# A change to a kernel

A Trainium2 kernel in raw Bass. Each change is traced through the code before it is run; then its result is given, and at the end why.

## The inputs

The reference program's inputs, by name, type and shape:

~~~text
x: float32 [8, 56, 128]
ctx_1024: float32 [8, 1500, 128]
g_xattn: float32 [1]
g_ffn: float32 [1]
L0_xattn_w_q: float32 [128, 1024]
L0_xattn_w_k: float32 [128, 1024]
L0_xattn_w_v: float32 [128, 1024]
L0_xattn_w_o: float32 [1024, 128]
L0_ffn_router_w: float32 [128, 14]
L0_ffn_rms_w: float32 [14, 128]
L0_ffn_w1: float32 [14, 128, 256]
L0_ffn_w2: float32 [14, 256, 128]
L0_ffn_rms_w_s: float32 [2, 128]
L0_ffn_w1_s: float32 [2, 128, 256]
L0_ffn_w2_s: float32 [2, 256, 128]
~~~

## The kernel

This version passes the check below. Parts that the changes do not touch are left out, as marked.

~~~python
from contextlib import ExitStack
# ... lines 2 to 7 stand in the diff
AX = mybir.AxisListType
B, Q, D = 8, 56, 128
KEYS = 1500
HEADS, HEAD = 16, 64
INNER = HEADS * HEAD
ROUTED, SHARED, HIDDEN = 14, 2, 256
EXPERTS = ROUTED + SHARED
TOKENS = B * Q
P = 128
PAIRS = B // 2
ROWS = 2 * Q
SLOT = 64
BANK = 512
KC = 12
KP = KEYS // KC
# ... lines 23 to 26 left out
LN_EPS = 1e-5
RMS_EPS = 1.1920929e-07
# ... lines 29 to 33 left out
RING_JOBS = (
    ["wkT0", "wkT1", "wqT0", "wqT1", "ctxT"]
    + [f"A{g}" for g in range(GROUPS)]
    + [f"K{s}" for s in range(4)] + ["xnT"] + [f"K{s}" for s in range(4, HEADS)]
    + ["wvT0", "wvT1"] + [f"M{g}" for g in range(GROUPS)]
)
for _t in range(PAIRS):
# ... lines 41 to 46 stand in the diff
G_BATCH_STEPS = 1 + HEADS * G_HEAD_STEPS
ACT_JOBS = [j for n, j in enumerate(RING_JOBS) if j[0] in "PC" or (n % 2 == 0 and j != "xnT")]
DVE_JOBS = [j for j in RING_JOBS if j not in ACT_JOBS]
def build(nc, A, out):
    ctx = ExitStack()
    with ctx:
        def sb(name, shape, dt=FP32):
            return ctx.enter_context(nc.sbuf_tensor(name, shape, dt))
        def pb(name, shape, dt=FP32):
            return ctx.enter_context(nc.psum_tensor(name, shape, dt))
        def sem(name):
# ... lines 58 to 64 stand in the diff
        wvT = wkT
        A_T = sb("A_T", [P, HEADS, D])
        M = sb("M", [P, HEADS, D])
        x_rows = sb("x_rows", [ROWS, PAIRS, D])
        xn_rows = sb("xn_rows", [ROWS, PAIRS, D])
        xnT = sb("xnT", [P, B, SLOT])
        ctx_head = sb("ctx_head", [Q, B, D])
# ... lines 72 to 78 left out
        hidden = [hidden_slots[:, s, :, :] for s in range(2)]
        square_junk = hidden_slots[:, :, :, :].rearrange("p s c n -> p (s c n)")
        ident = sb("ident", [P, P])
# ... lines 82 to 86 left out
        ln_stats = sb("ln_stats", [ROWS, PAIRS, 6])
        ln_mv = sb("ln_mv", [ROWS, PAIRS, 2])
        ln_var = sb("ln_var", [ROWS, PAIRS])
        ln_rstd = sb("ln_rstd", [ROWS, PAIRS])
        minus_half = sb("minus_half", [ROWS, PAIRS])
        gate_col = sb("gate_col", [P, 2])
        tanh_col = sb("tanh_col", [P, 2])
# ... lines 94 to 97 left out
        guard_ok = sb("guard_ok", [1, 1], INT32)
        x1 = sb("x1", [ROWS, PAIRS, D])
        router_w = sb("router_w", [P, ROUTED])
        rms_rows = sb("rms_rows", [EXPERTS, D])
# ... lines 102 to 114 stand in the diff
        rank = sb("rank", [ROWS, PAIRS, ROUTED])
        hit = [sb(f"hit{i}", [ROWS, PAIRS, ROUTED]) for i in range(2)]
        tie = [sb(f"tie{i}", [ROWS, PAIRS, ROUTED]) for i in range(2)]
        pick = [sb(f"pick{i}", [ROWS, PAIRS, ROUTED]) for i in range(2)]
        rest = sb("rest", [ROWS, PAIRS, ROUTED])
        chosen = sb("chosen", [ROWS, PAIRS, ROUTED])
# ... lines 121 to 123 left out
        exp_sum = sb("exp_sum", [ROWS, PAIRS])
        top_sum = sb("top_sum", [ROWS, PAIRS])
        gate_den = sb("gate_den", [ROWS, PAIRS])
# ... lines 127 to 133 stand in the diff
        prob_space = probs[:, :, :, :].rearrange("p s h k -> p (s h k)")
        mix_space = mixT[:, :, :].rearrange("p h n -> p (h n)")
        g_ctx = lay(key_space, 0, KP, KC * D).rearrange("p (c d) -> p c d", c=KC)
# ... lines 137 to 143 left out
        g_acc = lay(prob_space, 384, Q, D)
        attn_all = lay(mix_space, 0, ROWS, PAIRS * D).rearrange("p (t d) -> p t d", t=PAIRS)
# ... lines 146 to 148 left out
        g_attn_dram = nc.dram_tensor("g_attn_dram", [TOKENS, D], FP32, kind="Internal").ap()
        ring = pb("ring", [P, RING_BANKS, BANK])
# ... lines 151 to 156 stand in the diff
            ring_filled act_drained dve_drained vector_steps
# ... lines 158 to 166 stand in the diff
            g_stored g_loaded g_x1_ready""".split()
        S = {n: sem(n) for n in names}
        ctx_loaded = [sem(f"ctx_loaded{b}") for b in range(B)]
        def bank_of(job):
            return RING_JOBS.index(job) % RING_BANKS
        def evacuated(job):
            if job in ACT_JOBS:
                return S["act_drained"], ACT_JOBS.index(job) + 1
            return S["dve_drained"], DVE_JOBS.index(job) + 1
        def wait_bank_free(pe, job):
            n = RING_JOBS.index(job)
            if n >= RING_BANKS:
                pe.wait_ge(*evacuated(RING_JOBS[n - RING_BANKS]))
        def wait_filled(eng, job):
            eng.wait_ge(S["ring_filled"], RING_JOBS.index(job) + 1)
        def bank(job, cols=BANK, rows=P):
            return ring[0:rows, bank_of(job), 0:cols]
        def evacuation(job):
            kind = job.rstrip("0123456789.")
            if kind in ("wkT", "wqT", "wvT"):
                dst = {"wkT": wkT, "wqT": wqT, "wvT": wvT}[kind]
# ... lines 188 to 193 left out
            if kind in "AM":
                g = int(job[1:])
                dst = {"A": A_T, "M": M}[kind]
# ... lines 197 to 203 left out
            bb, half = int(job.split(".")[1]), int(job.split(".")[2])
            return (mixT[:, 8 * half:8 * half + 8, bb * Q:bb * Q + Q],
                    bank(job, 8 * Q).rearrange("p (h q) -> p h q", h=8))
        block = ctx.enter_context(nc.Block())
        @block.sync
# ... lines 209 to 217 stand in the diff
                    .then_inc(ctx_loaded[b], 16)
            sp.dma_start(w1[:, 0:SHARED, :], A["L0_ffn_w1_s"].rearrange("e p f -> p e f"))\
                .then_inc(S["w1_loaded"], 16)
            sp.dma_start(w2[:, 0:SHARED, :, :],
                         A["L0_ffn_w2_s"].rearrange("e (c p) n -> p e c n", p=P))\
                .then_inc(S["w2_loaded"], 16)
            sp.dma_start(w1[:, SHARED:EXPERTS, :], A["L0_ffn_w1"].rearrange("e p f -> p e f"))\
                .then_inc(S["w1_loaded"], 16)
            sp.dma_start(w2[:, SHARED:EXPERTS, :, :],
                         A["L0_ffn_w2"].rearrange("e (c p) n -> p e c n", p=P))\
                .then_inc(S["w2_loaded"], 16)
# ... lines 229 to 235 stand in the diff
            nc.gpsimd.memset(ident[:, :], 0.0).then_inc(S["ident_zero"], 1)
            nc.gpsimd.memset(minus_half[:, :], -0.5)
            pool.wait_ge(S["ident_zero"], 1)
            nc.gpsimd.affine_select(out=ident[:, :], in_=ident[:, :], compare_op=ALU.not_equal,
# ... lines 240 to 256 left out
            nc.gpsimd.affine_select(out=causal_all[:, :, :], in_=causal_all[:, :, :],
                                    compare_op=ALU.is_ge, fill=MASKED, base=0,
                                    pattern=[[-1, KC], [-KC, 5]], channel_multiplier=1)\
# ... lines 260 to 301 stand in the diff
                wait_bank_free(pe, job)
                for i in range(4):
                    c = 4 * n + i
                    last = nc.tensor.transpose(ring[:, bank_of(job), i * P:(i + 1) * P],
                                               src[:, c * P:(c + 1) * P], ident[:, :])
                last.then_inc(S["ring_filled"], 1)
# ... lines 308 to 318 left out
            last.then_inc(S["ring_filled"], 1)
            for g in range(GROUPS):
# ... lines 321 to 323 left out
                wait_bank_free(pe, f"A{g}")
# ... lines 325 to 330 left out
                last.then_inc(S["ring_filled"], 1)
            def project_keys(s):
                job = f"K{s}"
                if s % 4 == 0:
                    pe.wait_ge(*evacuated(f"A{s // 4}"))
# ... lines 336 to 338 left out
                nc.tensor.matmul(ring[:, bank_of(job), 0:B * Q], A_T[:, s, :], ctx_headT[:, :],
                                 start=True, stop=True).then_inc(S["ring_filled"], 1)
# ... lines 341 to 347 left out
            last.then_inc(S["ring_filled"], 1)
            for s in range(4, HEADS):
                project_keys(s)
            def scores(t):
# ... lines 352 to 355 left out
                for half in range(2):
                    if t == 0:
                        pe.wait_ge(*evacuated(f"K{8 * half + 7}"))
                        pe.wait_ge(*evacuated(f"K{8 * half + 6}"))
# ... lines 360 to 366 left out
            def transpose_probs(t):
                pe.wait_ge(S["probs_ready"], t + 1)
                for g in range(GROUPS):
# ... lines 370 to 374 left out
                    last.then_inc(S["ring_filled"], 1)
            def mix_context(t):
                for half in range(2):
                    pe.wait_ge(*evacuated(f"P{t}.{2 * half}"))
                    pe.wait_ge(*evacuated(f"P{t}.{2 * half + 1}"))
                    for bb in range(2):
                        job = f"C{t}.{bb}.{half}"
                        wait_bank_free(pe, job)
                        nc.tensor.matmul(ring[:, bank_of(job), 0:8 * Q], ctx_head[:, 2 * t + bb, :],
                                         probsT[:, 8 * half:8 * half + 8, bb * Q:(bb + 1) * Q],
                                         start=True, stop=True).then_inc(S["ring_filled"], 1)
            def attention_out(t):
# ... lines 387 to 389 left out
                else:
                    pe.wait_ge(S["x1_ready"], t)
# ... lines 392 to 399 left out
            pe.wait_ge(S["wv_loaded"], 16)
# ... lines 401 to 403 left out
            for g in range(GROUPS):
# ... lines 405 to 413 left out
                last.then_inc(S["ring_filled"], 1)
            pe.wait_ge(S["rms_loaded"], 32)
            nc.tensor.transpose(misc_ps[:, 0:EXPERTS], rms_rows[:, :], ident[0:EXPERTS, 0:EXPERTS])\
                .then_inc(S["rms_filled"], 1)
            for t in range(PAIRS):
                if t + 1 < PAIRS:
# ... lines 420 to 435 stand in the diff
                    for c in range(KC):
                        last = nc.tensor.transpose(ring[:, c // 4, (c % 4) * KP:(c % 4 + 1) * KP],
                                                   g_ctx[:, c, :], ident[0:KP, 0:KP])
                    last.then_inc(S["g_ctxT_filled"], 1)
                    with pe.Fori(0, HEADS) as h:
# ... lines 441 to 462 left out
                        for c in range(KC):
                            last = nc.tensor.matmul(attn_ps[:, 0:Q], g_ctx[:, c, :], g_probT[:, c, :],
                                                    start=(c == 0), stop=(c == KC - 1))
                        last.then_inc(S["g_mix_filled"], 1)
                        pe.wait_ge(S["g_mix_ready"], n + 1)
                        nc.tensor.matmul(misc_ps[0:Q, 0:D], g_mixT[:, :],
# ... lines 469 to 510 stand in the diff
                for u in range(4):
                    e = i * 4 + (LOOP_FROM + u)
# ... lines 513 to 530 stand in the diff
                          A["x"].rearrange("b q d -> (b q) d").rearrange("(t p) d -> p t d", p=ROWS))\
                .then_inc(S["x_loaded"], 16)
# ... lines 533 to 546 stand in the diff
                        dst, src = evacuation(job)
                        wait_filled(act, job)
                        nc.scalar.activation(dst, src, ACT.Copy).then_inc(S["act_drained"], 1)
            def square_sum(n, column, src):
                if n:
                    act.wait_ge(S["squares_done"], n)
                rows, cols = src.shape[0], src.shape[1]
# ... lines 554 to 556 left out
            def context_squares(batches):
                for b in batches:
                    act.wait_ge(ctx_loaded[b], 16)
                    square_sum(GROUPS + b, GROUPS + b, ctx_all[:, b, :])
            def softmax_exp(t):
                act.wait_ge(S["shifted_ready"], t + 1)
                nc.scalar.activation(probs[:, t % 2, :, :], probs[:, t % 2, :, :], ACT.Exp)\
# ... lines 564 to 584 stand in the diff
                with act.Fori(0, B) as b:
                    act.wait_ge(S["g_ctxT_filled"], b + 1)
                    nc.scalar.activation(g_ctxT.rearrange("p (k n) -> p k n", k=3),
                                         ring[:, 0:3, 0:4 * KP], ACT.Copy)\
                        .then_inc(S["g_ctxT_ready"], 1)
                    with act.Fori(0, HEADS) as h:
# ... lines 591 to 605 left out
                        nc.scalar.activation(g_mixT[:, :], attn_ps[:, 0:Q], ACT.Copy)\
                            .then_inc(S["g_mix_ready"], 1)
                    act.wait_ge(S["g_vector_steps"], (b + 1) * G_BATCH_STEPS)
                    act.dma_start(g_attn_dram[bass.ds(b * Q, Q), :], g_acc[:, :])\
                        .then_inc(S["g_stored"], 16)
                act.wait_ge(S["g_stored"], 16 * B)
# ... lines 612 to 619 stand in the diff
            def silu(slot):
                nc.scalar.activation(hidden[slot], ring[:, 2 * slot:2 * slot + 2, 0:TOKENS],
                                     ACT.Silu).then_inc(S["hidden_ready"], 1)
            for e in range(LOOP_FROM):
                act.wait_ge(S["hidden_filled"], e + 1)
                if e >= 2:
                    act.wait_ge(S["expert_done"], e - 1)
                silu(e % 2)
            with act.Fori(0, LOOP_STEPS) as i:
                for u in range(4):
                    e = i * 4 + (LOOP_FROM + u)
                    act.wait_ge(S["hidden_filled"], e + 1)
                    act.wait_ge(S["expert_done"], e - 1)
                    silu((LOOP_FROM + u) % 2)
            act.wait_ge(S["hidden_filled"], EXPERTS)
            act.wait_ge(S["expert_done"], EXPERTS - 2)
            silu((EXPERTS - 1) % 2)
        @block.vector
        def _(dve):
            steps = [0]
            def then_wait(instruction):
                steps[0] += 1
                instruction.then_inc(S["vector_steps"], 1)
                dve.wait_ge(S["vector_steps"], steps[0])
            def evacuate_own(jobs):
                for job in jobs:
                    if job in DVE_JOBS:
                        dst, src = evacuation(job)
                        wait_filled(dve, job)
                        nc.vector.tensor_copy(dst, src).then_inc(S["dve_drained"], 1)
            def moments(rows):
                for t in range(PAIRS):
                    last = nc.vector.bn_stats(ln_stats[:, t, :], rows[:, t, :])
                then_wait(last)
# ... lines 654 to 659 stand in the diff
                .then_inc(S["ln1_var_ready"], 1)
            cut = [RING_JOBS.index(j) for j in ("K0", "wvT0", "P0.0")]
            evacuate_own(RING_JOBS[:cut[0]])
            dve.wait_ge(S["ln1_rstd_ready"], 1)
            for t in range(PAIRS):
                last = nc.vector.tensor_scalar(xn_rows[:, t, :], x_rows[:, t, :], ln_mv[:, t, 0:1],
                                               ln_rstd[:, t:t + 1], ALU.subtract, ALU.mult)
# ... lines 667 to 670 left out
            def softmax_shift(t):
                p = probs[:, t % 2, :, :]
                if t >= 2:
                    dve.wait_ge(S["ring_filled"], RING_JOBS.index(f"P{t - 2}.{GROUPS - 1}") + 1)
                for half in range(2):
                    dve.wait_ge(S["scores_ready"], 2 * t + half + 1)
                    nc.vector.scalar_tensor_tensor(
# ... lines 678 to 680 left out
                        op0=ALU.mult, op1=ALU.add).then_inc(S["scores_read"], 1)
                dve.wait_ge(S["scores_read"], 2 * t + 2)
                then_wait(nc.vector.tensor_reduce(row_max[:, :], p, AX.X, ALU.max))
                nc.vector.tensor_tensor(p, p, row_max[:, :].unsqueeze(2).to_broadcast([P, HEADS, Q]),
                                        ALU.subtract).then_inc(S["shifted_ready"], 1)
            def softmax_normalise(t):
                p = probs[:, t % 2, :, :]
                dve.wait_ge(S["exp_ready"], t + 1)
                then_wait(nc.vector.tensor_reduce(row_sum[:, :], p, AX.X, ALU.add))
                then_wait(nc.vector.reciprocal(row_inv[:, :], row_sum[:, :]))
                nc.vector.tensor_tensor(p, p, row_inv[:, :].unsqueeze(2).to_broadcast([P, HEADS, Q]),
                                        ALU.mult).then_inc(S["probs_ready"], 1)
            def first_residual(t):
                dve.wait_ge(S["attn_done"], t + 1)
                nc.vector.scalar_tensor_tensor(out=x1[:, t, :], in0=attn_ps[0:ROWS, 0:D],
# ... lines 696 to 716 stand in the diff
                        AX.X, ALU.max))
                    then_wait(nc.vector.tensor_tensor(guard_prod[:, :], guard_pair[:, 0:1],
# ... lines 719 to 727 stand in the diff
                    nc.vector.tensor_copy(g_xnT[:, :], xnT[:, bass.ds(b, 1), 0:Q]
                                          .rearrange("p a q -> p (a q)"))
                    nc.vector.tensor_copy(g_ctx.rearrange("p c d -> p (c d)"),
                                          ctx_all[:, bass.ds(b, 1), :].rearrange("p a n -> p (a n)"))\
                        .then_inc(S["g_batch_ready"], 1)
                    with dve.Fori(0, HEADS) as h:
# ... lines 734 to 739 left out
                        nc.vector.tensor_scalar(g_prob.rearrange("p (k n) -> p k n", k=3),
                                                ring[0:Q, 0:3, 0:4 * KP], SCALE, MASKED,
                                                ALU.mult, ALU.add).then_inc(S["g_vector_steps"], 1)
                        dve.wait_ge(S["g_vector_steps"], done + 1)
                        for k in range(3):
                            src = ring[0:Q, k, 0:4 * KP].rearrange("p (c n) -> p c n", c=4)
                            dst = g_prob[:, k * 4 * KP:(k + 1) * 4 * KP]
# ... lines 747 to 761 left out
                        nc.vector.tensor_tensor(g_acc[:, :], g_acc[:, :], misc_ps[0:Q, 0:D], ALU.add)\
# ... lines 763 to 765 left out
                for t in range(PAIRS):
                    last = nc.vector.scalar_tensor_tensor(
                        out=x1[:, t, :], in0=attn_all[:, t, :], scalar=tanh_col[0:ROWS, 0:1],
# ... lines 769 to 791 stand in the diff
                wide(ratio), ALU.mult))
            then_wait(nc.vector.tensor_reduce(logit_max[:, :], logits[:, :, :], AX.X, ALU.max))
            nc.vector.tensor_tensor(shifted[:, :, :], logits[:, :, :], wide(logit_max), ALU.subtract)\
                .then_inc(S["logits_ready"], 1)
            dve.wait_ge(S["router_exp_ready"], 1)
            dve.wait_ge(S["moe_consts_ready"], 1)
            nc.vector.tensor_reduce(exp_sum[:, :], expo[:, :, :], AX.X, ALU.add)
            for i, values in enumerate((expo, rest)):
                then_wait(nc.vector.tensor_reduce(top[i][:, :], values[:, :, :], AX.X, ALU.max))
                then_wait(nc.vector.tensor_tensor(hit[i][:, :, :], values[:, :, :], wide(top[i]),
                                                  ALU.is_ge))
                then_wait(nc.vector.tensor_tensor(tie[i][:, :, :], hit[i][:, :, :], rank[:, :, :],
                                                  ALU.mult))
                then_wait(nc.vector.tensor_reduce(best_rank[i][:, :], tie[i][:, :, :], AX.X, ALU.max))
                then_wait(nc.vector.tensor_tensor(pick[i][:, :, :], tie[i][:, :, :],
                                                  wide(best_rank[i]), ALU.is_equal))
                if i == 0:
                    then_wait(nc.vector.scalar_tensor_tensor(
                        out=rest[:, :, :], in0=pick[0][:, :, :], scalar=-2.0, in1=expo[:, :, :],
                        op0=ALU.mult, op1=ALU.add))
            then_wait(nc.vector.tensor_tensor(pick[0][:, :, :], pick[0][:, :, :], pick[1][:, :, :],
                                              ALU.add))
            then_wait(nc.vector.tensor_tensor(chosen[:, :, :], pick[0][:, :, :], expo[:, :, :],
                                              ALU.mult))
            then_wait(nc.vector.tensor_reduce(top_sum[:, :], chosen[:, :, :], AX.X, ALU.add))
            then_wait(nc.vector.scalar_tensor_tensor(out=gate_den[:, :], in0=exp_sum[:, :],
# ... lines 818 to 837 stand in the diff
                add_expert(e % 2, static_gate(e))
            with dve.Fori(0, LOOP_STEPS) as i:
                for u in range(4):
                    e = i * 4 + (LOOP_FROM + u)
                    dve.wait_ge(S["expert_done"], e + 1)
# ... lines 843 to 856 stand in the diff
        "L0_ffn_rms_w_s", "L0_ffn_w1_s", "L0_ffn_w2_s"]
def kernel(**inputs):
# ... lines 859 to 873 left out
~~~

## The check

Each version is built for the chip and then run in the instruction-level simulator with its race detector on. The run must end, and the outputs must be finite and agree with the reference within bounds. A version can fail by a data race, a semaphore race, a deadlock, NaN or inf, wrong values, a read of memory that it has not written, or a refusal by the build. The simulator fills memory that was never written with NaN and refuses most reads of bytes that still belong to an earlier tile.

## Change 1, to the kernel above

~~~diff
--- before.py
+++ after.py
@@ -2,6 +2,7 @@
 import concourse.bass as bass
 from concourse import mybir
 FP32 = mybir.dt.float32
+FP32R = mybir.dt.float32r
 INT32 = mybir.dt.int32
 ACT = mybir.ActivationFunctionType
 ALU = mybir.AluOpType
@@ -41,6 +42,8 @@
     RING_JOBS += [f"P{_t}.{g}" for g in range(GROUPS)]
     RING_JOBS += [f"C{_t}.{bb}.{half}" for half in range(2) for bb in range(2)]
 RING_BANKS = 4
+WARM_PRODUCTS = 8
+GUARD_AT = PAIRS - 2
 LOOP_FROM = 3
 LOOP_STEPS = (EXPERTS - LOOP_FROM - 1) // 4
 G_HEAD_STEPS = 4
@@ -58,7 +61,7 @@
             return ctx.enter_context(nc.semaphore(name))
         wq = sb("wq", [P, INNER])
         wk = sb("wk", [P, INNER])
-        wv = sb("wv", [P, INNER])
+        wv = wk
         wo = sb("wo", [P, CHUNKS, D])
         wqT = sb("wqT", [P, CHUNKS, D])
         wkT = sb("wkT", [P, CHUNKS, D])
@@ -102,13 +105,21 @@
         rms_cols = sb("rms_cols", [P, EXPERTS])
         w1 = sb("w1", [P, EXPERTS, HIDDEN])
         w2 = sb("w2", [P, EXPERTS, 2, D])
-        w1_scaled = [sb(f"w1_scaled{s}", [P, HIDDEN]) for s in range(2)]
-        pow_base = sb("pow_base", [ROWS, 3, PAIRS])
-        pow_exp = sb("pow_exp", [ROWS, 3, PAIRS])
-        pow_out = sb("pow_out", [ROWS, 3, PAIRS])
+        w1_full = sb("w1_full", [P, HIDDEN])
+        w1_hi = [sb(f"w1_hi{s}", [P, HIDDEN], FP32R) for s in range(2)]
+        w1_lo = [sb(f"w1_lo{s}", [P, HIDDEN], FP32R) for s in range(2)]
+        h_base = sb("h_base", [ROWS, PAIRS])
+        h_scale = sb("h_scale", [ROWS, PAIRS])
+        ln2_var = sb("ln2_var", [ROWS, PAIRS])
+        ln2_inv = sb("ln2_inv", [ROWS, PAIRS])
+        ratio_square = sb("ratio_square", [ROWS, PAIRS])
+        half = sb("half", [ROWS, PAIRS])
+        warm = sb("warm", [P, P])
         ratio = sb("ratio", [ROWS, PAIRS])
         h_rows = sb("h_rows", [ROWS, PAIRS, D])
         hT = sb("hT", [P, TOKENS])
+        hT_hi = sb("hT_hi", [P, TOKENS], FP32R)
+        hT_lo = sb("hT_lo", [P, TOKENS], FP32R)
         logits = sb("logits", [ROWS, PAIRS, ROUTED])
         shifted = sb("shifted", [ROWS, PAIRS, ROUTED])
         expo = sb("expo", [ROWS, PAIRS, ROUTED])
@@ -127,7 +138,6 @@
         gate_inv = sb("gate_inv", [ROWS, PAIRS])
         gates = sb("gates", [ROWS, EXPERTS, PAIRS])
         moe = sb("moe", [ROWS, PAIRS, D])
-        result = sb("result", [ROWS, PAIRS, D])
         def lay(space, at, rows, n):
             return space[0:rows, at:at + n]
         key_space = keyproj[:, :, :].rearrange("p h n -> p (h n)")
@@ -151,6 +161,9 @@
         score_ps = pb("score_ps", [P, 2, BANK])
         attn_ps = pb("attn_ps", [P, BANK])
         misc_ps = pb("misc_ps", [P, BANK])
+        first_tiles = (PAIRS - 1) * ROWS
+        h_parts = [(range(PAIRS - 1), slice(0, first_tiles), misc_ps),
+                   ([PAIRS - 1], slice(first_tiles, TOKENS), attn_ps)]
         names = """wk_loaded wq_loaded wv_loaded wo_loaded x_loaded ctx_head_loaded gates_loaded
             router_loaded rms_loaded w1_loaded w2_loaded
             ident_zero ident_ready causal_zero causal_slots causal_ready slots_zero moe_consts_ready
@@ -158,9 +171,10 @@
             ln1_var_ready ln1_rstd_ready xn_ready tanh_ready
             scores_ready scores_read shifted_ready exp_ready probs_ready attn_done x1_ready
             squares_done guard_max_ready guard_rows_ready guard_ready
-            pow_base_ready pow_ready h_ready hT_filled hT_ready rms_filled rms_ready
+            warm_ready table_loaded h_base_ready h_scale_ready g_h_scale_ready g_h_ready g_moment_steps ratio_square_ready
+            ratio_ready h_ready hT_filled hT_ready hT_full_ready hT_hi_ready rms_filled rms_ready
             logits_filled logits_ready router_exp_ready
-            w1_scaled_ready hidden_filled hidden_ready expert_done acc_done result_ready stored
+            w1_full_ready w1_hi_ready w1_scaled_ready hidden_filled hidden_ready expert_done acc_done last_tile_done result_ready stored
             g_batch_ready g_ctxT_filled g_ctxT_ready g_A_ready
             g_key_filled g_key_ready g_score_filled g_max_ready g_exp_ready g_prob_ready
             g_probT_filled g_probT_ready g_mix_filled g_mix_ready g_out_filled g_vector_steps
@@ -209,9 +223,18 @@
         def _(sp):
             sp.dma_start(wk[:, :], A["L0_xattn_w_k"]).then_inc(S["wk_loaded"], 16)
             sp.dma_start(wq[:, :], A["L0_xattn_w_q"]).then_inc(S["wq_loaded"], 16)
-            sp.dma_start(wv[:, :], A["L0_xattn_w_v"]).then_inc(S["wv_loaded"], 16)
             sp.dma_start(wo[:, :, :], A["L0_xattn_w_o"].rearrange("(c p) n -> p c n", p=P))\
                 .then_inc(S["wo_loaded"], 16)
+            sp.wait_ge(S["ring_filled"], RING_JOBS.index("wkT1") + 1)
+            sp.dma_start(wv[:, :], A["L0_xattn_w_v"]).then_inc(S["wv_loaded"], 16)
+            sp.dma_start(gate_col[:, 0:1], A["g_xattn"].partition_broadcast(P))\
+                .then_inc(S["gates_loaded"], 16)
+            sp.dma_start(gate_col[:, 1:2], A["g_ffn"].partition_broadcast(P))\
+                .then_inc(S["gates_loaded"], 16)
+            sp.dma_start(rms_rows[0:SHARED, :], A["L0_ffn_rms_w_s"]).then_inc(S["rms_loaded"], 16)
+            sp.dma_start(rms_rows[SHARED:EXPERTS, :], A["L0_ffn_rms_w"])\
+                .then_inc(S["rms_loaded"], 16)
+            sp.dma_start(router_w[:, :], A["L0_ffn_router_w"]).then_inc(S["router_loaded"], 16)
             for b in range(B):
                 sp.dma_start(ctx_all[:, b, :],
                              A["ctx_1024"][b, :, :].rearrange("(p c) d -> p (c d)", c=KC))\
@@ -229,7 +252,7 @@
             out_rows = out.rearrange("b q d -> (b q) d").rearrange("(t p) d -> p t d", p=ROWS)
             for t in range(PAIRS):
                 sp.wait_ge(S["result_ready"], t + 1)
-                sp.dma_start(out_rows[:, t, :], result[:, t, :]).then_inc(S["stored"], 16)
+                sp.dma_start(out_rows[:, t, :], moe[:, t, :]).then_inc(S["stored"], 16)
             sp.wait_ge(S["stored"], 16 * PAIRS)
         @block.gpsimd
         def _(pool):
@@ -260,42 +283,55 @@
                 .then_inc(S["causal_ready"], 1)
             nc.gpsimd.iota(rank[:, :, :], pattern=[[0, PAIRS], [-1, ROUTED]], base=ROUTED,
                            channel_multiplier=0, allow_small_or_imprecise_dtypes=True)
-            nc.gpsimd.memset(pow_exp[:, 0, :], -0.5)
-            nc.gpsimd.memset(pow_exp[:, 1, :], 0.5)
-            nc.gpsimd.memset(pow_exp[:, 2, :], -0.5)
-            nc.gpsimd.memset(gates[:, 0:SHARED, :], 1.0).then_inc(S["moe_consts_ready"], 1)
-            def scale_w1(e, slot):
-                nc.gpsimd.tensor_scalar(w1_scaled[slot][:, :], w1[:, e, :], rms_col(e), None,
-                                        ALU.mult).then_inc(S["w1_scaled_ready"], 1)
-            def rms_col(e):
-                return rms_cols[:, bass.ds(e, 1)]
-            def scale_w1(e):
-                nc.gpsimd.tensor_tensor(w1_scaled[e % 2][:, :], w1[:, e, :],
-                                        rms_cols[:, e:e + 1].to_broadcast([P, HIDDEN]),
-                                        ALU.mult).then_inc(S["w1_scaled_ready"], 1)
+            nc.gpsimd.memset(half[:, :], 0.5).then_inc(S["moe_consts_ready"], 1)
+            def scale_w1(slot, e, weights, factors):
+                scale = factors.to_broadcast([P, HIDDEN])
+                nc.gpsimd.tensor_tensor(w1_full[:, :], weights, scale, ALU.mult)\
+                    .then_inc(S["w1_full_ready"], 1)
+                nc.gpsimd.tensor_tensor(w1_hi[slot][:, :], weights, scale, ALU.mult)\
+                    .then_inc(S["w1_hi_ready"], 1)
+                pool.wait_ge(S["w1_hi_ready"], e + 1)
+                pool.wait_ge(S["w1_full_ready"], e + 1)
+                nc.gpsimd.tensor_tensor(w1_lo[slot][:, :], w1_full[:, :],
+                                        w1_hi[slot][:, :].bitcast(FP32), ALU.subtract)\
+                    .then_inc(S["w1_scaled_ready"], 1)
+            def scale_w1_static(e):
+                if e:
+                    pool.wait_ge(S["w1_scaled_ready"], e)
+                scale_w1(e % 2, e, w1[:, e, :], rms_cols[:, e:e + 1])
             pool.wait_ge(S["rms_ready"], 1)
             pool.wait_ge(S["w1_loaded"], 32)
             for e in range(2):
-                scale_w1(e)
-            pool.wait_ge(S["pow_base_ready"], 1)
+                scale_w1_static(e)
             pool.wait_ge(S["moe_consts_ready"], 1)
-            nc.gpsimd.tensor_tensor(pow_out[:, :, :], pow_base[:, :, :], pow_exp[:, :, :], ALU.pow)\
-                .then_inc(S["pow_ready"], 1)
+            for t in range(PAIRS):
+                pool.wait_ge(S["h_base_ready"], t + 1)
+                nc.gpsimd.tensor_tensor(h_scale[:, t:t + 1], h_base[:, t:t + 1],
+                                        minus_half[:, 0:1], ALU.pow)\
+                    .then_inc(S["h_scale_ready"], 1)
+            nc.gpsimd.tensor_tensor(h_scale[:, 0:PAIRS - 1], h_base[:, 0:PAIRS - 1],
+                                    minus_half[:, 0:PAIRS - 1], ALU.pow)\
+                .then_inc(S["g_h_scale_ready"], 1)
+            pool.wait_ge(S["ratio_square_ready"], 1)
+            nc.gpsimd.tensor_tensor(ratio[:, :], ratio_square[:, :], half[:, :], ALU.pow)\
+                .then_inc(S["ratio_ready"], 1)
             pool.wait_ge(S["hidden_filled"], 1)
-            scale_w1(2)
+            scale_w1_static(2)
             with pool.Fori(0, LOOP_STEPS) as i:
                 for u in range(4):
                     e = i * 4 + (LOOP_FROM + u)
                     pool.wait_ge(S["hidden_filled"], e - 1)
-                    nc.gpsimd.tensor_tensor(
-                        w1_scaled[(LOOP_FROM + u) % 2][:, :],
-                        w1[:, bass.ds(e, 1), :].rearrange("p a f -> p (a f)"),
-                        rms_cols[:, bass.ds(e, 1)].to_broadcast([P, HIDDEN]), ALU.mult)\
-                        .then_inc(S["w1_scaled_ready"], 1)
+                    pool.wait_ge(S["w1_scaled_ready"], e)
+                    scale_w1((LOOP_FROM + u) % 2, e,
+                             w1[:, bass.ds(e, 1), :].rearrange("p a f -> p (a f)"),
+                             rms_cols[:, bass.ds(e, 1)])
             pool.wait_ge(S["hidden_filled"], EXPERTS - 2)
-            scale_w1(EXPERTS - 1)
+            scale_w1_static(EXPERTS - 1)
         @block.tensor
         def _(pe):
+            pe.wait_ge(S["warm_ready"], 1)
+            for _n in range(WARM_PRODUCTS):
+                nc.tensor.matmul(misc_ps[:, 0:P], warm[:, :], warm[:, :], start=True, stop=True)
             pe.wait_ge(S["ident_ready"], 1)
             def transpose_weights(name, src, n):
                 job = f"{name}{n}"
@@ -420,16 +456,17 @@
                     scores(t + 1)
                 transpose_probs(t)
                 mix_context(t)
-                if t == PAIRS - 1:
+                if t == GUARD_AT:
                     pe.wait_ge(S["guard_max_ready"], 1)
                     pe.wait_ge(S["rms_ready"], 1)
                     for k in range(2):
                         last = nc.tensor.transpose(misc_ps[0:1, k * P:(k + 1) * P],
                                                    guard_max[:, k:k + 1], ident[:, :])
                     last.then_inc(S["guard_rows_ready"], 1)
+                if t == PAIRS - 1:
+                    pe.wait_ge(S["guard_ready"], 1)
+                    ok = pe.value_load(guard_ok[0:1, 0:1], min_val=0, max_val=1)
                 attention_out(t)
-            pe.wait_ge(S["guard_ready"], 1)
-            ok = pe.value_load(guard_ok[0:1, 0:1], min_val=0, max_val=1)
             with pe.If(ok < 1):
                 with pe.Fori(0, B) as b:
                     pe.wait_ge(S["g_batch_ready"], b + 1)
@@ -469,42 +506,58 @@
                                          M[:, bass.ds(h, 1), :].rearrange("p a d -> p (a d)"),
                                          start=True, stop=True).then_inc(S["g_out_filled"], 1)
                 pe.wait_ge(S["g_vector_steps"], B * G_BATCH_STEPS)
-            pe.wait_ge(S["h_ready"], 1)
-            for t in range(PAIRS):
-                last = nc.tensor.transpose(attn_ps[:, t * ROWS:(t + 1) * ROWS], h_rows[:, t, :],
-                                           ident[0:ROWS, 0:ROWS])
-            last.then_inc(S["hT_filled"], 1)
-            pe.wait_ge(S["hT_ready"], 1)
-            pe.wait_ge(S["router_loaded"], 16)
-            for t in range(PAIRS):
-                last = nc.tensor.matmul(misc_ps[0:ROWS, t * ROUTED:(t + 1) * ROUTED],
-                                        hT[:, t * ROWS:(t + 1) * ROWS], router_w[:, :],
-                                        start=True, stop=True)
-            last.then_inc(S["logits_filled"], 1)
-            def hidden_products(slot):
+                pe.wait_ge(S["g_h_ready"], 1)
+            def transpose_rows(part):
+                tiles, cols, sums = h_parts[part]
+                pe.wait_ge(S["h_ready"], tiles[-1] + 1)
+                for t in tiles:
+                    last = nc.tensor.transpose(sums[:, t * ROWS:(t + 1) * ROWS], h_rows[:, t, :],
+                                               ident[0:ROWS, 0:ROWS])
+                last.then_inc(S["hT_filled"], 1)
+            def router_logits():
+                pe.wait_ge(S["router_loaded"], 16)
+                pe.wait_ge(S["hT_full_ready"], 2)
+                for t in range(PAIRS):
+                    last = nc.tensor.matmul(misc_ps[0:ROWS, t * ROUTED:(t + 1) * ROUTED],
+                                            hT[:, t * ROWS:(t + 1) * ROWS], router_w[:, :],
+                                            start=True, stop=True)
+                last.then_inc(S["logits_filled"], 1)
+            def hidden_products(slot, cols=slice(0, TOKENS)):
                 for c in range(2):
-                    last = nc.tensor.matmul(ring[:, 2 * slot + c, 0:TOKENS],
-                                            w1_scaled[slot][:, c * P:(c + 1) * P], hT[:, :],
-                                            start=True, stop=True)
-                last.then_inc(S["hidden_filled"], 1)
-            def expert_output(slot, w2_chunk):
+                    hi, lo = (w[slot][:, c * P:(c + 1) * P] for w in (w1_hi, w1_lo))
+                    sums = ring[:, 2 * slot + c, cols]
+                    nc.tensor.matmul(sums, hi, hT_hi[:, cols], start=True, stop=False)
+                    nc.tensor.matmul(sums, hi, hT_lo[:, cols], start=False, stop=False)
+                    last = nc.tensor.matmul(sums, lo, hT_hi[:, cols], start=False, stop=True)
+                return last
+            def expert_output(slot, w2_chunk, tile_done=None):
                 for t in range(PAIRS):
                     for c in range(2):
                         last = nc.tensor.matmul(score_ps[0:ROWS, slot, t * D:(t + 1) * D],
                                                 hidden[slot][:, c, t * ROWS:(t + 1) * ROWS],
                                                 w2_chunk(c), start=(c == 0), stop=(c == 1))
-                last.then_inc(S["expert_done"], 1)
+                    if tile_done:
+                        last.then_inc(tile_done, 1)
+                if not tile_done:
+                    last.then_inc(S["expert_done"], 1)
             def static_w2(e):
                 return lambda c: w2[:, e, c, :]
-            pe.wait_ge(S["w1_scaled_ready"], 1)
-            hidden_products(0)
-            pe.wait_ge(S["w1_scaled_ready"], 2)
-            hidden_products(1)
+            transpose_rows(0)
+            for e in range(2):
+                pe.wait_ge(S["w1_scaled_ready"], e + 1)
+                pe.wait_ge(S["hT_ready"], 1)
+                hidden_products(e, h_parts[0][1])
+            pe.wait_ge(S["x1_ready"], PAIRS)
+            transpose_rows(1)
+            pe.wait_ge(S["hT_ready"], 2)
+            for e in range(2):
+                hidden_products(e, h_parts[1][1]).then_inc(S["hidden_filled"], 1)
+            router_logits()
             pe.wait_ge(S["w2_loaded"], 32)
             pe.wait_ge(S["hidden_ready"], 1)
             expert_output(0, static_w2(0))
             pe.wait_ge(S["w1_scaled_ready"], 3)
-            hidden_products(0)
+            hidden_products(0).then_inc(S["hidden_filled"], 1)
             pe.wait_ge(S["hidden_ready"], 2)
             expert_output(1, static_w2(1))
             with pe.Fori(0, LOOP_STEPS) as i:
@@ -513,18 +566,18 @@
                     slot = (LOOP_FROM + u) % 2
                     pe.wait_ge(S["w1_scaled_ready"], e + 1)
                     pe.wait_ge(S["hidden_ready"], e - 1)
-                    hidden_products(slot)
+                    hidden_products(slot).then_inc(S["hidden_filled"], 1)
                     pe.wait_ge(S["hidden_ready"], e)
                     pe.wait_ge(S["acc_done"], e - 2)
                     expert_output(1 - slot, lambda c: w2[:, bass.ds(e - 1, 1), c, :]
                                   .rearrange("p a n -> p (a n)"))
             pe.wait_ge(S["w1_scaled_ready"], EXPERTS)
             pe.wait_ge(S["hidden_ready"], EXPERTS - 2)
-            hidden_products((EXPERTS - 1) % 2)
+            hidden_products((EXPERTS - 1) % 2).then_inc(S["hidden_filled"], 1)
             for e in range(EXPERTS - 2, EXPERTS):
                 pe.wait_ge(S["hidden_ready"], e + 1)
                 pe.wait_ge(S["acc_done"], e - 1)
-                expert_output(e % 2, static_w2(e))
+                expert_output(e % 2, static_w2(e), S["last_tile_done"] if e == EXPERTS - 1 else None)
         @block.scalar
         def _(act):
             act.dma_start(x_rows[:, :, :],
@@ -533,14 +586,9 @@
             act.dma_start(ctx_head[:, :, :],
                           A["ctx_1024"][:, 0:Q, :].rearrange("b k d -> k b d"))\
                 .then_inc(S["ctx_head_loaded"], 16)
-            act.dma_start(gate_col[:, 0:1], A["g_xattn"].partition_broadcast(P))\
-                .then_inc(S["gates_loaded"], 16)
-            act.dma_start(gate_col[:, 1:2], A["g_ffn"].partition_broadcast(P))\
-                .then_inc(S["gates_loaded"], 16)
-            act.dma_start(rms_rows[0:SHARED, :], A["L0_ffn_rms_w_s"]).then_inc(S["rms_loaded"], 16)
-            act.dma_start(rms_rows[SHARED:EXPERTS, :], A["L0_ffn_rms_w"])\
-                .then_inc(S["rms_loaded"], 16)
-            act.dma_start(router_w[:, :], A["L0_ffn_router_w"]).then_inc(S["router_loaded"], 16)
+            act.wait_ge(S["warm_ready"], 1)
+            nc.scalar.activation(tanh_col[0:1, 0:1], warm[0:1, 0:1], ACT.Exp)\
+                .then_inc(S["table_loaded"], 1)
             def evacuate_own(jobs):
                 for job in jobs:
                     if job in ACT_JOBS:
@@ -564,21 +612,23 @@
                     .then_inc(S["exp_ready"], 1)
             cut = [RING_JOBS.index(j) for j in ("K8", "wvT0", "P0.0")]
             evacuate_own(RING_JOBS[:cut[0]])
-            act.wait_ge(S["gates_loaded"], 32)
-            nc.scalar.activation(tanh_col[:, :], gate_col[:, :], ACT.Tanh).then_inc(S["tanh_ready"], 1)
             act.wait_ge(S["causal_zero"], 1)
             for g in range(GROUPS):
                 act.wait_ge(*evacuated(f"A{g}"))
                 square_sum(g, g, A_T[:, 4 * g:4 * g + 4, :].rearrange("p h d -> p (h d)"))
             evacuate_own(RING_JOBS[cut[0]:cut[1]])
             evacuate_own(RING_JOBS[cut[1]:cut[2]])
+            context_squares(range(0, 1))
+            act.wait_ge(S["gates_loaded"], 32)
+            act.wait_ge(S["table_loaded"], 1)
+            nc.scalar.activation(tanh_col[:, :], gate_col[:, :], ACT.Tanh).then_inc(S["tanh_ready"], 1)
             softmax_exp(0)
             for t in range(PAIRS):
                 evacuate_own([f"P{t}.{g}" for g in range(GROUPS)])
                 if t + 1 < PAIRS:
                     softmax_exp(t + 1)
                 evacuate_own([f"C{t}.{bb}.{half}" for half in range(2) for bb in range(2)])
-                context_squares([range(0, 3), range(3, 6), range(6, 8), []][t])
+                context_squares([range(1, 4), range(4, 8), [], []][t])
             act.wait_ge(S["guard_ready"], 1)
             ok = act.value_load(guard_ok[0:1, 0:1], min_val=0, max_val=1)
             with act.If(ok < 1):
@@ -612,8 +662,14 @@
                 act.dma_start(attn_all[:, :, :], g_attn_dram.rearrange("(t p) d -> p t d", p=ROWS))\
                     .then_inc(S["g_loaded"], 16)
                 act.wait_ge(S["g_loaded"], 16)
-            act.wait_ge(S["hT_filled"], 1)
-            nc.scalar.activation(hT[:, :], attn_ps[:, 0:TOKENS], ACT.Copy).then_inc(S["hT_ready"], 1)
+            for part, (_tiles, cols, sums) in enumerate(h_parts):
+                act.wait_ge(S["hT_filled"], part + 1)
+                nc.scalar.activation(hT_hi[:, cols], sums[:, cols], ACT.Copy)\
+                    .then_inc(S["hT_hi_ready"], 1)
+            for part, (_tiles, cols, sums) in enumerate(h_parts):
+                act.wait_ge(S["hT_ready"], part + 1)
+                nc.scalar.activation(hT[:, cols], sums[:, cols], ACT.Copy)\
+                    .then_inc(S["hT_full_ready"], 1)
             act.wait_ge(S["logits_ready"], 1)
             nc.scalar.activation(expo[:, :, :], shifted[:, :, :], ACT.Exp)\
                 .then_inc(S["router_exp_ready"], 1)
@@ -654,6 +710,7 @@
                 for t in range(PAIRS):
                     last = nc.vector.bn_aggr(ln_mv[:, t, :], ln_stats[:, t, :])
                 then_wait(last)
+            nc.vector.memset(warm[:, :], 0.0).then_inc(S["warm_ready"], 1)
             dve.wait_ge(S["x_loaded"], 16)
             moments(x_rows)
             nc.vector.tensor_scalar(ln_var[:, :], ln_mv[:, :, 1], LN_EPS, None, ALU.add)\
@@ -696,21 +753,40 @@
                                                scalar=tanh_col[0:ROWS, 0:1], in1=x_rows[:, t, :],
                                                op0=ALU.mult, op1=ALU.add)\
                     .then_inc(S["x1_ready"], 1)
+            def second_moments(tiles, after_step=then_wait):
+                for t in tiles:
+                    last = nc.vector.bn_stats(ln_stats[:, t, :], x1[:, t, :])
+                after_step(last)
+                for t in tiles:
+                    last = nc.vector.bn_aggr(ln_mv[:, t, :], ln_stats[:, t, :])
+                after_step(last)
+                cols = slice(tiles[0], tiles[-1] + 1)
+                return nc.vector.tensor_scalar(h_base[:, cols], ln_mv[:, cols, 1],
+                                               1.0 + RMS_EPS, LN_EPS * RMS_EPS, ALU.mult, ALU.add)
+            def normalised(t):
+                return nc.vector.tensor_scalar(h_rows[:, t, :], x1[:, t, :], ln_mv[:, t, 0:1],
+                                               h_scale[:, t:t + 1], ALU.subtract, ALU.mult)
             softmax_shift(0)
             evacuate_own(RING_JOBS[cut[1]:cut[2]])
             softmax_normalise(0)
             dve.wait_ge(S["rms_filled"], 1)
             nc.vector.tensor_copy(rms_cols[:, :], misc_ps[:, 0:EXPERTS]).then_inc(S["rms_ready"], 1)
             dve.wait_ge(S["tanh_ready"], 1)
+            nc.vector.tensor_copy(gates[:, 0:SHARED, :], tanh_col[0:ROWS, 1:2].unsqueeze(2)
+                                  .to_broadcast([ROWS, SHARED, PAIRS]))
             for t in range(PAIRS):
                 if t + 1 < PAIRS:
                     softmax_shift(t + 1)
                     softmax_normalise(t + 1)
-                else:
+                if t == GUARD_AT:
                     dve.wait_ge(S["squares_done"], GROUPS + B)
                     nc.vector.tensor_reduce(guard_max[:, 0:1], guard_parts[:, 0:GROUPS], AX.X, ALU.max)
                     nc.vector.tensor_reduce(guard_max[:, 1:2], guard_parts[:, GROUPS:GROUPS + B],
                                             AX.X, ALU.max).then_inc(S["guard_max_ready"], 1)
+                if t >= 1:
+                    dve.wait_ge(S["h_scale_ready"], t)
+                    normalised(t - 1).then_inc(S["h_ready"], 1)
+                if t == GUARD_AT:
                     dve.wait_ge(S["guard_rows_ready"], 1)
                     then_wait(nc.vector.tensor_reduce(
                         guard_pair[:, :], misc_ps[0:1, 0:2 * P].rearrange("p (k n) -> p k n", k=2),
@@ -719,9 +795,13 @@
                                                       guard_pair[:, 1:2], ALU.mult))
                     nc.vector.tensor_scalar(guard_ok[:, :], guard_prod[:, :], GUARD_LIMIT, None,
                                             ALU.is_lt).then_inc(S["guard_ready"], 1)
+                if t == PAIRS - 1:
+                    dve.wait_ge(S["guard_ready"], 1)
+                    ok = dve.value_load(guard_ok[0:1, 0:1], min_val=0, max_val=1)
                 first_residual(t)
-            dve.wait_ge(S["guard_ready"], 1)
-            ok = dve.value_load(guard_ok[0:1, 0:1], min_val=0, max_val=1)
+                if t < PAIRS - 1:
+                    dve.wait_ge(S["x1_ready"], t + 1)
+                    second_moments([t]).then_inc(S["h_base_ready"], 1)
             with dve.If(ok < 1):
                 with dve.Fori(0, B) as b:
                     nc.vector.memset(g_acc[:, :], 0.0).then_inc(S["g_vector_steps"], 1)
@@ -769,23 +849,36 @@
                         in1=x_rows[:, t, :], op0=ALU.mult, op1=ALU.add)
                 last.then_inc(S["g_x1_ready"], 1)
                 dve.wait_ge(S["g_x1_ready"], 1)
+                g_steps = [0]
+                def g_then_wait(instruction):
+                    g_steps[0] += 1
+                    instruction.then_inc(S["g_moment_steps"], 1)
+                    dve.wait_ge(S["g_moment_steps"], g_steps[0])
+                second_moments(range(PAIRS - 1), g_then_wait)
+            def subtract_hi(part):
+                _tiles, cols, sums = h_parts[part]
+                dve.wait_ge(S["hT_hi_ready"], part + 1)
+                nc.vector.tensor_tensor(hT_lo[:, cols], sums[:, cols], hT_hi[:, cols].bitcast(FP32),
+                                        ALU.subtract).then_inc(S["hT_ready"], 1)
             dve.wait_ge(S["x1_ready"], PAIRS)
-            moments(x1)
-            nc.vector.tensor_scalar(pow_base[:, 0:2, :],
-                                    ln_mv[:, :, 1].unsqueeze(1).to_broadcast([ROWS, 2, PAIRS]),
-                                    1.0 + RMS_EPS, LN_EPS * RMS_EPS, ALU.mult, ALU.add)
-            nc.vector.tensor_scalar(pow_base[:, 2, :], ln_mv[:, :, 1], LN_EPS, None, ALU.add)\
-                .then_inc(S["pow_base_ready"], 1)
-            dve.wait_ge(S["pow_ready"], 1)
-            for t in range(PAIRS):
-                last = nc.vector.tensor_scalar(h_rows[:, t, :], x1[:, t, :], ln_mv[:, t, 0:1],
-                                               pow_out[:, 0, t:t + 1], ALU.subtract, ALU.mult)
-            last.then_inc(S["h_ready"], 1)
-            then_wait(nc.vector.tensor_tensor(ratio[:, :], pow_out[:, 1, :], pow_out[:, 2, :],
-                                              ALU.mult))
+            second_moments([PAIRS - 1]).then_inc(S["h_base_ready"], 1)
+            with dve.If(ok < 1):
+                dve.wait_ge(S["g_h_scale_ready"], 1)
+                for t in range(PAIRS - 1):
+                    last = normalised(t)
+                last.then_inc(S["g_h_ready"], 1)
+            subtract_hi(0)
+            dve.wait_ge(S["h_scale_ready"], PAIRS)
+            normalised(PAIRS - 1).then_inc(S["h_ready"], 1)
+            then_wait(nc.vector.tensor_scalar(ln2_var[:, :], ln_mv[:, :, 1], LN_EPS, None, ALU.add))
+            then_wait(nc.vector.reciprocal(ln2_inv[:, :], ln2_var[:, :]))
+            nc.vector.tensor_tensor(ratio_square[:, :], h_base[:, :], ln2_inv[:, :], ALU.mult)\
+                .then_inc(S["ratio_square_ready"], 1)
+            subtract_hi(1)
             def wide(col):
                 return col[:, :].unsqueeze(2).to_broadcast([ROWS, PAIRS, ROUTED])
             dve.wait_ge(S["logits_filled"], 1)
+            dve.wait_ge(S["ratio_ready"], 1)
             then_wait(nc.vector.tensor_tensor(
                 logits[:, :, :],
                 misc_ps[0:ROWS, 0:PAIRS * ROUTED].rearrange("p (t e) -> p t e", t=PAIRS),
@@ -818,20 +911,21 @@
                                                      scalar=GATE_EPS, in1=top_sum[:, :],
                                                      op0=ALU.mult, op1=ALU.add))
             then_wait(nc.vector.reciprocal(gate_inv[:, :], gate_den[:, :]))
+            then_wait(nc.vector.tensor_scalar(gate_inv[:, :], gate_inv[:, :],
+                                              tanh_col[0:ROWS, 1:2], None, ALU.mult))
             then_wait(nc.vector.tensor_tensor(
                 gates[:, SHARED:EXPERTS, :].rearrange("p e t -> p t e"), chosen[:, :, :],
                 wide(gate_inv), ALU.mult))
-            def add_expert(slot, gate):
+            def add_expert(slot, gate, before=moe):
                 for t in range(PAIRS):
                     last = nc.vector.scalar_tensor_tensor(
                         out=moe[:, t, :], in0=score_ps[0:ROWS, slot, t * D:(t + 1) * D],
-                        scalar=gate(t), in1=moe[:, t, :], op0=ALU.mult, op1=ALU.add)
+                        scalar=gate(t), in1=before[:, t, :], op0=ALU.mult, op1=ALU.add)
                 last.then_inc(S["acc_done"], 1)
             def static_gate(e):
                 return lambda t: gates[:, e, t:t + 1]
             dve.wait_ge(S["expert_done"], 1)
-            nc.vector.tensor_copy(moe[:, :, :].rearrange("p t d -> p (t d)"), score_ps[0:ROWS, 0, :])\
-                .then_inc(S["acc_done"], 1)
+            add_expert(0, static_gate(0), before=x1)
             for e in range(1, LOOP_FROM):
                 dve.wait_ge(S["expert_done"], e + 1)
                 dve.wait_ge(S["acc_done"], e)
@@ -843,14 +937,13 @@
                     dve.wait_ge(S["acc_done"], e)
                     add_expert((LOOP_FROM + u) % 2, lambda t: gates[:, bass.ds(e, 1), t]
                                .rearrange("p a -> p a"))
-            dve.wait_ge(S["expert_done"], EXPERTS)
             dve.wait_ge(S["acc_done"], EXPERTS - 1)
-            add_expert((EXPERTS - 1) % 2, static_gate(EXPERTS - 1))
-            dve.wait_ge(S["acc_done"], EXPERTS)
+            e = EXPERTS - 1
             for t in range(PAIRS):
-                nc.vector.scalar_tensor_tensor(out=result[:, t, :], in0=moe[:, t, :],
-                                               scalar=tanh_col[0:ROWS, 1:2], in1=x1[:, t, :],
-                                               op0=ALU.mult, op1=ALU.add)\
+                dve.wait_ge(S["last_tile_done"], t + 1)
+                nc.vector.scalar_tensor_tensor(
+                    out=moe[:, t, :], in0=score_ps[0:ROWS, e % 2, t * D:(t + 1) * D],
+                    scalar=gates[:, e, t:t + 1], in1=moe[:, t, :], op0=ALU.mult, op1=ALU.add)\
                     .then_inc(S["result_ready"], 1)
 _INS = ["x", "ctx_1024", "g_xattn", "g_ffn", "L0_xattn_w_q", "L0_xattn_w_k", "L0_xattn_w_v",
         "L0_xattn_w_o", "L0_ffn_router_w", "L0_ffn_rms_w", "L0_ffn_w1", "L0_ffn_w2",
~~~

### Trace

1. The diff, in order.
 - Constants `FP32R`, `WARM_PRODUCTS = 8`, `GUARD_AT = 2`.
 - `wv = wk`; `w1_hi/w1_lo`, `hT_hi/hT_lo`, `h_base`, `h_scale`, `half` and `warm` added; `result`, `pow_*` and `w1_scaled` dropped.
 - `h_parts`: tiles 0-2 in `misc_ps`, tile 3 in `attn_ps`. New semaphores.
 - SP: wv load after a wait; gate, rms and router loads moved in; output from `moe`.
 - Pool: three-step w1 split, per-tile `h_scale`, `ratio`.
 - PE: warm products, guard at t=2, two-part transposes, three-product hidden sums, `last_tile_done` per tile.
 - ACT: table warm-up, moved tanh, moved squares, `hT_hi` and `hT` copies.
 - DVE: per-tile moments, early guard, `subtract_hi`, gates times tanh, last expert added tile by tile.

2. Alias `wv = wk`. Does the wv DMA overwrite wk under its readers? SP waits `ring_filled` >= index("wkT1")+1 = 2. Both wk transpose jobs carry that increment, and MATMULs complete in program order. The job needs wk, ident and, earlier on PE, `warm_ready`, so no cycle forms with the later SP loads. Closed.

3. Warm-up. `warm` is memset by DVE before `warm_ready`; PE and ACT wait for it. ACT's Exp writes `tanh_col[0:1,0:1]`, and the tanh waits `table_loaded`. The DVE gates copy waits `tanh_ready`. The products write `misc_ps` first, and the rms transpose follows on the same PE. Closed.

4. Guard at t=2. `squares_done` must reach GROUPS+8. The squares cover context 0, then 1-3 at t=0, then 4-7 at t=1: eight. DVE at t=2 runs shift and normalise 3 first, needing ACT's exp 3, which follows the P2 evacuations. PE issues the P2 transposes that these read before waiting for `guard_max_ready`. DVE then waits `h_scale_ready` >= 2, and Pool needs only `rms_ready`, w1 and `h_base_ready`. `guard_rows_ready` follows on PE. No cycle.

5. `h_scale`. Pool trips t=0..3 wait `h_base_ready` 1..4. DVE normalises tile t-1 at t=1,2,3 and gives `h_ready` 1..3; tile 3 gives 4. Pool then rewrites columns 0-2 always. Can that meet a DVE read? `h_base_ready` 4 comes from a DVE instruction behind `normalised(2)`, so those reads precede it. In the fallback DVE waits `g_h_scale_ready`, rewrites rows 0-2 and raises `g_h_ready`; PE waits for that inside its If. Closed.

6. `ratio`: `h_base` is read after `h_scale_ready` 4, and `ln2_var` and `ln2_inv` are behind `then_wait`. sqrt(h_base/(var+eps)) equals the old product of powers. `half` is memset by Pool before `moe_consts_ready`, which Pool waits for. Values agree.

7. h transposes. Part 0 fills `misc_ps` columns 0-335; guard rows there were read before `guard_ready`. ACT copies hi0, raises `hT_hi_ready` 1, and DVE subtracts after it. ACT's later full copy of `misc_ps` waits `hT_ready` 1. Part 1 in `attn_ps` waits `x1_ready` 4, so DVE's residual read is over. ACT and DVE alternate there through `hT_hi_ready` 2 and `hT_ready` 2. Router sums overwrite `misc_ps` only after `hT_full_ready` 2. Each bank has one user at a time.

8. Hidden products. The first two experts write columns 0-335 and later 336-447 of the same banks with `start=True` each time. The Trainium skill's PSUM page says the first matmul clears bits over the whole bank, not data. The first group is already finished, so its data stays. All four operand tiles of these products are written as FP32R. Closed.

9. w1 slots. Pool for e=3 waits `hidden_filled` 2 (product 1 done, slot 1) and `w1_scaled_ready` 3, protecting `w1_full`. For e=8 it waits 7 and 8. For e=15 it waits 14 and 15. Inside, hi and full wait e+1. Counts match LOOP_STEPS = 3, e=3..14. The SBUF growth is about 1 KiB after the removals, and the total cannot be formed from the printed lines.

10. Last expert. PE runs `expert_output(e % 2, static_w2(e), S["last_tile_done"] if e == EXPERTS - 1 else None)`. Slot is 15 % 2 = 1. Tile t writes `score_ps[0:ROWS, slot, t * D:(t + 1) * D]`: partitions 0-111, columns 0-127, 128-255, 256-383, 384-511. `score_ps` is [P, 2, 512] fp32, so the four tiles share one 2 KiB bank. After tile 0's two products `last_tile_done` is 1. PE has no wait before tile 1 and goes on writing.

11. DVE meanwhile does `dve.wait_ge(S["last_tile_done"], t + 1)` and reads `score_ps[0:ROWS, e % 2, t * D:(t + 1) * D]`. At t=0 it reads columns 0-127 of slot 1. Does anything keep that read away from PE's tile 1 write? The other gate, `acc_done` >= 15, concerns expert 14 in slot 0. If it arrives after all four tiles, the reads are late, but nothing requires that: PE needs only `acc_done` 14 and `hidden_ready` 16 to start. The removed `dve.wait_ge(S["expert_done"], EXPERTS)` was the wait for the whole bank.

12. Is it a fault, since the columns are disjoint? The PSUM page states that a TensorE write with a VectorE read on one bank and quadrant at once collides, even in disjoint columns, and that guards must go by bank and quadrant. Both accesses span the same quadrants. For tiles t=0,1,2 the read is unordered with the writes of tiles t+1..3; for t=3 it is ordered.

13. Remaining tail. `add_expert(0, ..., before=x1)` replaces the final residual, and gates carry tanh, so the algebra holds. `acc_done` counts 1..15, then `result_ready` per tile feeds SP's read of `moe[:, t, :]`. No further fault.

14. Weighing. Waits, counts and values otherwise hold; the fallback is ordered too. The exposed place is the bank of `score_ps` slot 1 in the last expert, where PE writes later tiles while DVE reads earlier ones with no order between them. The forecast is a PSUM bank conflict reported as a data race. The doubt is whether the detector flags disjoint columns of one bank.

Verdict before the run: it fails with a data race (chance of passing: 34 in 100).

### Result

The version failed with a data race.

~~~text
PsumBankConflict: PSUM bank conflict (core 0): DVE READ(score_ps) and the earlier PE WRITE(score_ps) both use PSUM bank 5, partitions 0-31, and nothing orders them: the earlier instruction is PE instruction #499 and engine DVE is only synchronized with PE instructions through #493.
Prior Instruction I-960 :  PE Matmult out=[dt.float32@score_ps_set+896:[[1024, 112], [1, 128]]] in=[dt.float32@w2_set+3968:[[4096, 128], [1, 128]], dt.float32@hidden_slots_set+1680:[[1792, 128], [1, 112]]] start_tensor_calc=False stop_tensor_calc=True tile_size=(128, 128) tile_position=(0, 0)  update:S[last_tile_done]++1
Current Instruction I-1711 : DVE TensorScalarPtr wait:S[last_tile_done]>=1 out=[dt.float32@moe_set:[[512, 112], [1, 128]]] in=[dt.float32@score_ps_set+512:[[1024, 112], [1, 128]], dt.float32@gates_set+60:[[64, 112], [1, 1]], dt.float32@moe_set:[[512, 112], [1, 128]]] op0=AluOpType.mult reverse0=False op1=AluOpType.add reverse1=False apply_transpose=False is_tensor_scalar_addr=False is_scalar_tensor_tensor=True is_tensor_tensor_scan=False negate_second_output=False  update:S[result_ready]++1
~~~

## Trying a fix

Steps 10 to 12 found it: PE #499 (I-960) writes `score_ps_set+896`, tile 3, while I-1711 reads `+512`, tile 0, both in bank 5, with DVE synchronized only through #493. Each last-expert tile needs its own bank; the idle `ring` has four, keeping tile-wise overlap.

~~~diff
--- before.py
+++ after.py
@@ -533,6 +533,8 @@
             def expert_output(slot, w2_chunk, tile_done=None):
                 for t in range(PAIRS):
+                    sums = (ring[0:ROWS, t, 0:D] if tile_done
+                            else score_ps[0:ROWS, slot, t * D:(t + 1) * D])
                     for c in range(2):
-                        last = nc.tensor.matmul(score_ps[0:ROWS, slot, t * D:(t + 1) * D],
+                        last = nc.tensor.matmul(sums,
                                                 hidden[slot][:, c, t * ROWS:(t + 1) * ROWS],
                                                 w2_chunk(c), start=(c == 0), stop=(c == 1))
@@ -943,5 +945,5 @@
                 dve.wait_ge(S["last_tile_done"], t + 1)
                 nc.vector.scalar_tensor_tensor(
-                    out=moe[:, t, :], in0=score_ps[0:ROWS, e % 2, t * D:(t + 1) * D],
+                    out=moe[:, t, :], in0=ring[0:ROWS, t, 0:D],
                     scalar=gates[:, e, t:t + 1], in1=moe[:, t, :], op0=ALU.mult, op1=ALU.add)\
                     .then_inc(S["result_ready"], 1)
~~~

Tile t now uses `ring` bank t. PE starts after `hidden_ready` 16, when both slots' `Silu` reads of the four banks have finished. DVE reads tile t after `last_tile_done` t+1, while later writes go to other banks. No space or count changes. The remaining risks are a stale ring access in left-out code and wrong values that the early stop hid; neither seems likely. Chance of passing: 89 in 100.

The patched version passed the check.

The run confirms the forecast: the check passes with the last expert's tiles in `ring` banks 0 to 3. It shows neither how often the two engines overlap nor anything of a chip, on which the patched version was not run. The patch cures the fault, adds no wait, and keeps the per-tile waits and stores. It gives up no part of the change. The printed code shows no other per-tile handover to mend.

## Why change 1 failed

The deciding rule is in the Trainium skill's PSUM page: two engines are kept apart by bank and quadrant, even at disjoint columns. Before the change `dve.wait_ge(S["expert_done"], EXPERTS)` protected these reads, since that count rose only after all four tiles.

A chip would be harmed when the accesses overlap: that page gives `PSUM_COLLISION`, status 1004 and mostly wrong reads (not run).

The trace in hindsight. The forecast was right. Steps 10 to 12 decided it, and they hold.

One false step. Step 4 says "Pool needs only `rms_ready`, w1 and `h_base_ready`"; Pool also waits `moe_consts_ready`, raised by its own earlier memset, and its own `w1_full_ready`, `w1_hi_ready` and, for expert 1, `w1_scaled_ready`. The no-cycle finding stands.

The result settles step 14's doubt: the checker does flag disjoint columns of one bank. Step 11 names only tile 1's write; step 12's unordered writes of tiles t+1..3 include the reported one. The trace named no second fault, and the patched version passed without a further mend.

To carry over. When one completion wait over several PSUM tiles is split into a wait per tile, check whether the tiles share a bank: a reader of a finished tile still conflicts with TensorE writes to later tiles in the same bank and quadrant when nothing orders the two.
